# A change to a kernel

A Trainium2 kernel in raw Bass. Each change is traced through the code before it is run; then its result is given, and at the end why.

## The inputs

From the reference program:

~~~python
kernel_name = 'mk_sandwich_d1_jaxref_r2_a9e720'
_drawn_inputs = setup_inputs
def setup_inputs(seed: int=0):
    np.random.seed(seed)
    _w = jnp.asarray
    def _L0_attn_setup():
        import jax, jax.numpy as jnp
        import numpy as np
        H = 16
        W = 128
        NEG = -1000000000.0
        key = jax.random.key(seed)
        k1, k2 = jax.random.split(key)
        x = jax.random.normal(k1, (4, 2048, 512), dtype=jnp.float32)
        w_qkv = jax.random.normal(k2, (512, 1536), dtype=jnp.float32) * 0.02
        return {'x': x, 'w_qkv': w_qkv}
    _L0_attn_in = _L0_attn_setup()
    def _L0_ffn_setup():
        import jax, jax.numpy as jnp
        import numpy as np
        B, S, H, F, E = (8, 1024, 512, 2048, 8)
        INIT_LAMBDA = 0.2
        key = jax.random.key(seed)
        ks = jax.random.split(key, 12)
        std = 0.02
        return {'hidden_states': jax.random.normal(ks[0], (B, S, H), jnp.float32), 'gate_w1': jax.random.normal(ks[1], (H, H), jnp.float32) * 0.01, 'gate_b1': jnp.zeros((H,), jnp.float32), 'gate_w2': jax.random.normal(ks[2], (E, H), jnp.float32) * 0.01, 'gate_b2': jnp.full((E,), INIT_LAMBDA, jnp.float32), 'W1': jax.random.normal(ks[3], (F, H), jnp.float32) * std, 'b1': jax.random.normal(ks[4], (F,), jnp.float32) * std, 'W2': jax.random.normal(ks[5], (H, F), jnp.float32) * std, 'b2': jax.random.normal(ks[6], (H,), jnp.float32) * std, 'TW1': jax.random.normal(ks[7], (E, F, H), jnp.float32) * std, 'Tb1': jax.random.normal(ks[8], (E, F), jnp.float32) * std, 'TW2': jax.random.normal(ks[9], (E, H, F), jnp.float32) * std, 'Tb2': jax.random.normal(ks[10], (E, H), jnp.float32) * std}
    _L0_ffn_in = _L0_ffn_setup()
    _d = {'L0_attn_x': _L0_attn_in['x'], 'L0_attn_w_qkv': _L0_attn_in['w_qkv'], 'L0_ffn_gate_w1': _L0_ffn_in['gate_w1'], 'L0_ffn_gate_b1': _L0_ffn_in['gate_b1'], 'L0_ffn_gate_w2': _L0_ffn_in['gate_w2'], 'L0_ffn_gate_b2': _L0_ffn_in['gate_b2'], 'L0_ffn_W1': _L0_ffn_in['W1'], 'L0_ffn_b1': _L0_ffn_in['b1'], 'L0_ffn_W2': _L0_ffn_in['W2'], 'L0_ffn_b2': _L0_ffn_in['b2'], 'L0_ffn_TW1': _L0_ffn_in['TW1'], 'L0_ffn_Tb1': _L0_ffn_in['Tb1'], 'L0_ffn_TW2': _L0_ffn_in['TW2'], 'L0_ffn_Tb2': _L0_ffn_in['Tb2']}
    _x0 = _d['L0_attn_x']
    _d['L0_attn_x'] = jax.random.normal(jax.random.fold_in(jax.random.key(seed), 1), (4, 2048, 512), dtype=_x0.dtype)
    del _x0
    return _d
def setup_inputs(seed=0):
    import zlib
    import numpy as np
    out = dict(_drawn_inputs(seed))
    spreads = {'L0_ffn_gate_b1': (0.0, 0.737), 'L0_ffn_gate_b2': (0.20000000298023224, 0.2)}
    factors = {'L0_ffn_gate_w1': 3.548, 'L0_ffn_Tb1': 4.153, 'L0_ffn_Tb2': 2.72}
    for name, (base, spread) in spreads.items():
        noise = np.random.default_rng([zlib.crc32(name.encode()), seed]).standard_normal(out[name].shape)
        drawn = base * np.exp(spread * noise) if base else spread * noise
        out[name] = jnp.asarray(drawn.astype(out[name].dtype))
    for name, factor in factors.items():
        out[name] = (out[name] * factor).astype(out[name].dtype)
    return out
~~~

## The kernel

This version passes the check below. Parts that the changes do not touch are left out, as marked.

~~~python
from contextlib import ExitStack
import concourse.bass as bass
from concourse import mybir
ALU = mybir.AluOpType
ACT = mybir.ActivationFunctionType
AX_X = mybir.AxisListType.X
F32 = mybir.dt.float32
F32R = mybir.dt.float32r
P = 128
D = 512
HEADS = 16
E = D // HEADS
WIN = 128
BATCH, SEQ = 4, 2048
TOKENS = BATCH * SEQ
CH = 512
TILES = CH // P
CHUNKS = TOKENS // CH
EPS = 1e-5
QH = 4
QUADS = HEADS // QH
SCALE = float(E) ** -0.5
FF = 2048
EXPERTS = 8
RING = 8
# ... lines 26 to 34 left out
def phase_qkv(nc, x, w_qkv, qk_dram, v_dram):
    KD = D // P
    PAIRS = CHUNKS // 2
# ... lines 38 to 41 left out
    with ExitStack() as ctx:
        def sb(name, shape, dt):
            return ctx.enter_context(nc.sbuf_tensor("a_" + name, shape, dt))
        def sem(name):
            return nc.alloc_semaphore("a_" + name)
# ... lines 47 to 49 left out
        ident = sb("ident", [P, P], F32)
# ... lines 51 to 61 left out
        turn = [ctx.enter_context(nc.psum_tensor(f"a_turn{i}", [P, CH], F32)) for i in range(2)]
        acc = [ctx.enter_context(nc.psum_tensor(f"a_acc{i}", [P, CH], F32)) for i in range(BANKS)]
# ... lines 64 to 74 left out
        turned = sem("turned")
# ... lines 76 to 85 left out
        with nc.Block() as block:
            @block.sync
            def _(sp):
                def load_x(i, p):
                    src = x[rows(2 * i + p), :].rearrange("(t p) d -> p t d", p=P)
                    sp.dma_start(x_in[:, p], src).then_inc(x_loaded[p], 16)
                def store(i, p):
                    c = 2 * i + p
                    for g in range(QKG):
                        dst = qk_dram[:, g // QUADS, :, g % QUADS, rows(c)].rearrange("s f t -> f s t")
                        sp.wait_ge(qk_lo_done, QKG * (c + 1) + g + 1)
                        sp.dma_start(dst, qk[:, g % SLOTS].bitcast(F32)).then_inc(qk_stored[g % SLOTS], 16)
                    sp.wait_ge(v_done, TILES * (c + 2))
                    for q in range(QUADS):
                        dst = v_dram[q, rows(c), :].rearrange("(t p) e -> p t e", p=P)
                        src = v[:, p, :, q * QH * E:(q + 1) * QH * E]
                        sp.dma_start(dst, src).then_inc(v_stored[p], 16)
# ... lines 103 to 119 left out
                for p in range(2):
                    sp.wait_ge(v_stored[p], 16 * QUADS * (1 + PAIRS))
            @block.gpsimd
            def _(pool):
                pool.memset(ident[:, :], 0.0).then_inc(const_done, 1)
# ... lines 125 to 128 left out
                for s in range(SLOTS):
                    pool.sem_inc(qk_stored[s], 16)
                for p in range(2):
                    pool.sem_inc(v_stored[p], 16 * QUADS)
            @block.scalar
            def _(act):
                act.sem_inc(v_done, TILES)
# ... lines 136 to 139 left out
                def xt_block(c, p, k):
                    act.wait_ge(turned, KD * (c + 1) + k + 1)
                    act.activation(xt_hi[:, p, k, :], turn[k % 2][:, :], ACT.Copy).then_inc(xt_hi_done, 1)
                def qk_group(i, p, g):
# ... lines 144 to 146 left out
                    act.activation(qk[:, g % SLOTS, 0, :], acc[g % BANKS][:, :], ACT.Copy).then_inc(qk_hi_done, 1)
                def v_tile(i, p, t):
# ... lines 149 to 151 left out
                    act.activation(v[:, p, t, :], acc[(QKG + t) % BANKS][:, :],
                                   ACT.Copy).then_inc(v_done, 1)
# ... lines 154 to 164 left out
                for k in range(KD):
                    act.wait_ge(w_loaded[k], 16)
                    act.activation(w_hi[:, k, :], w_in[:, k, :], ACT.Copy).then_inc(w_hi_done, 1)
                for k in range(KD):
                    xt_block(0, 0, k)
                with act.Fori(0, PAIRS - 1) as i:
                    chunk(i, 0)
                    chunk(i, 1)
                chunk(PAIRS - 1, 0)
                chunk(PAIRS - 1, 1, last=True)
            @block.vector
            def _(dve):
                dve.sem_inc(qk_lo_done, QKG)
                dve.sem_inc(xt_lo_done, 2)
# ... lines 179 to 182 left out
                def normalise(i, p):
                    c = 2 * i + p
                    dve.wait_ge(std_done, c + 1)
                    dve.reciprocal(rstd[:, :], std[:, :]).then_inc(rstd_done, 1)
                    dve.wait_ge(rstd_done, c + 1)
                    for t in range(TILES):
                        last = dve.tensor_scalar(xn[:, p, t, :], x_in[:, p, t, :], moments[:, t, 0:1],
                                                 rstd[:, t:t + 1], ALU.subtract, ALU.mult)
                    last.then_inc(xn_done, 1)
# ... lines 192 to 199 left out
                def chunk(i, p, last=False):
# ... lines 201 to 204 left out
                    if not last:
                        normalise(i + p, 1 - p)
# ... lines 207 to 211 left out
                normalise(0, 0)
# ... lines 213 to 217 left out
                with dve.Fori(0, PAIRS - 1) as i:
                    chunk(i, 0)
                    chunk(i, 1)
                chunk(PAIRS - 1, 0)
                chunk(PAIRS - 1, 1, last=True)
            @block.tensor
            def _(pe):
                pe.sem_inc(turned, KD)
                pe.wait_ge(const_done, 3)
                def turn_block(c, p, k):
                    pe.wait_ge(xn_done, c + 1)
                    pe.wait_ge(xt_lo_done, KD * c + k + 1)
                    for t in range(TILES):
                        mm = pe.transpose(turn[k % 2][:, t * P:(t + 1) * P], xn[:, p, t, k * P:(k + 1) * P], ident[:, :])
                    mm.then_inc(turned, 1)
                def product(out, terms):
                    for n, (lhs, rhs) in enumerate(terms):
                        mm = pe.matmul(out, lhs, rhs, start=(n == 0), stop=(n == len(terms) - 1))
                    return mm
                def group(c, p, g):
# ... lines 238 to 249 left out
                    for k in range(KD):
                        if g < QKG:
                            hi, lo = (w[:, k, g * P:(g + 1) * P] for w in (w_hi, w_lo))
                            th, tl = (t[:, p, k, :] for t in (xt_hi, xt_lo))
                            terms += [(hi, th), (hi, tl), (lo, th)]
                        else:
                            t = g - QKG
                            hi, lo = (w[:, k, 2 * D:3 * D] for w in (w_hi, w_lo))
                            th, tl = (x[:, p, k, t * P:(t + 1) * P] for x in (xt_hi, xt_lo))
                            terms += [(th, hi), (th, lo), (tl, hi)]
                    product(acc[g % BANKS][:, :], terms).then_inc(acc_done, 1)
                def chunk(i, p, last=False):
                    c = 2 * i + p
                    for g in range(GROUPS):
                        group(c, p, g)
                        if QKG - KD <= g < QKG and not last:
                            turn_block(c + 1, 1 - p, g - (QKG - KD))
                for k in range(KD):
                    turn_block(0, 0, k)
                pe.wait_ge(w_lo_done, KD)
                with pe.Fori(0, PAIRS - 1) as i:
                    chunk(i, 0)
                    chunk(i, 1)
                chunk(PAIRS - 1, 0)
                chunk(PAIRS - 1, 1, last=True)
# ... lines 275 to 285 stand in the diff
        def psum(name, shape):
            return ctx.enter_context(nc.psum_tensor("b_" + name, shape, F32))
        def sem(name):
            return nc.alloc_semaphore("b_" + name)
        q_st = sb("q_st", [P, QH, SEQ], F32R)
        k_st = sb("k_st", [P, QH, SEQ], F32R)
# ... lines 292 to 393 stand in the diff
                pool.wait_ge(const_done, 1)
                pool.affine_select(out=ident[:, :], in_=ident[:, :], compare_op=ALU.not_equal, fill=1.0,
                                   base=0, pattern=[[-1, P]], channel_multiplier=1).then_inc(const_done, 1)
                pool.wait_ge(const_done, 2)
# ... lines 398 to 563 stand in the diff
    with ExitStack() as ctx:
        def sb(name, shape, dt):
            return ctx.enter_context(nc.sbuf_tensor("c_" + name, shape, dt))
        def sem(name):
            return nc.alloc_semaphore("c_" + name)
        w_hi = sb("w_hi", [P, KD, D], F32R)
        w_lo = sb("w_lo", [P, KD, D], F32R)
        b1 = sb("b1", [P, KD], F32)
        ident = sb("ident", [P, P], F32)
        eps = sb("eps", [P, 1], F32)
        unused = sb("unused", [P, 1], F32)
        att = sb("att", [P, 2, TILES, D], F32)
        x_in = sb("x_in", [P, 2, TILES, D], F32)
        x1 = sb("x1", [P, 2, TILES, D], F32)
        y = sb("y", [P, 2, TILES, D], F32)
        w_in = sb("w_in", [P, KD, D], F32)
        yt_hi = sb("yt_hi", [P, 2, KD, CH], F32R)
        yt_lo = sb("yt_lo", [P, 2, KD, CH], F32R)
# ... lines 582 to 586 left out
        turn = [ctx.enter_context(nc.psum_tensor(f"c_turn{i}", [P, CH], F32)) for i in range(KD)]
        acc = [ctx.enter_context(nc.psum_tensor(f"c_acc{i}", [P, CH], F32)) for i in range(KD)]
# ... lines 589 to 592 left out
        loaded = [sem(f"loaded{i}") for i in range(2)]
# ... lines 594 to 604 left out
        turned = sem("turned")
# ... lines 606 to 614 left out
        def steps(eng, step):
            step(-2, 1, lambda d: d == 3)
            step(-1, 0, lambda d: d >= 2)
            step(-1, 1, lambda d: d >= 1)
            with eng.Fori(0, PAIRS - 2) as i:
                step(i, 0, lambda d: True)
                step(i, 1, lambda d: True)
            step(PAIRS - 2, 0, lambda d: True)
            step(PAIRS - 2, 1, lambda d: d < 3)
            step(PAIRS - 1, 0, lambda d: d < 2)
            step(PAIRS - 1, 1, lambda d: d < 1)
        with nc.Block() as block:
            @block.sync
            def _(sp):
                for p in range(2):
                    sp.sem_inc(x1_stored[p], 16)
                    sp.sem_inc(yt_stored[p], 32)
                def load(c, p):
                    rows = slice(c * CH, (c + 1) * CH) if isinstance(c, int) else bass.ds(c * CH, CH)
                    for q in range(QUADS):
                        sp.dma_start(att[:, p, :, q * P:(q + 1) * P],
                                     o_dram[q, rows, :].rearrange("(t p) e -> p t e", p=P)).then_inc(loaded[p], 16)
                    sp.dma_start(x_in[:, p], x[rows, :].rearrange("(t p) d -> p t d", p=P)).then_inc(x_loaded[p], 16)
                def store_x1(i, p):
                    c, p, _ = ahead(i, p, 3)
                    rows = bass.ds(CH * c, CH)
                    sp.wait_ge(x1_done, TILES * (c + 1))
                    sp.dma_start(x1_dram[rows, :].rearrange("(t p) d -> p t d", p=P), x1[:, p]).then_inc(x1_stored[p], 16)
                def store_yt(i, p):
                    c, p, _ = ahead(i, p, 1)
                    cols = bass.ds(CH * c, CH)
                    sp.wait_ge(lo_done, KD * (c + 2))
                    sp.sem_inc(lo_seen, 1)
                    for dst, half in ((yh_dram, yt_hi), (yl_dram, yt_lo)):
                        sp.dma_start(dst[:, cols].rearrange("(k p) t -> p k t", p=P),
                                     half[:, p].bitcast(F32)).then_inc(yt_stored[p], 16)
                def step(i, p, has, more=True):
                    if has(3):
                        c = 2 * i + p
                        store_x1(i, p)
                        if more:
                            load(c + 5, (p + 5) % 2)
                    if has(1):
                        store_yt(i, p)
                load(0, 0)
                sp.dma_start(w_in[:, :, :], gate_w1.rearrange("(k p) n -> p k n", p=P)).then_inc(w_loaded, 16)
                sp.dma_start(b1[:, :], gate_b1).then_inc(w_loaded, 16)
                load(1, 1)
# ... lines 663 to 665 left out
                with sp.Fori(0, PAIRS - 3) as i:
                    step(i, 0, lambda d: True)
                    step(i, 1, lambda d: True)
                step(PAIRS - 3, 0, lambda d: True)
                load_ahead(sp)
                step(PAIRS - 3, 1, lambda d: True, more=False)
# ... lines 672 to 675 left out
                for p in range(2):
                    sp.wait_ge(x1_stored[p], 16 * (1 + PAIRS))
                    sp.wait_ge(yt_stored[p], 32 * (1 + PAIRS))
            @block.gpsimd
            def _(pool):
                pool.memset(ident[:, :], 0.0).then_inc(const_done, 1)
# ... lines 682 to 685 left out
                def add_x(i, p):
                    c, p, before = ahead(i, p, 3)
                    pool.wait_ge(x_loaded[p], 16 * (before + 1))
                    for t in range(TILES):
                        pool.wait_ge(att_done, TILES * c + t + 1)
                        pool.tensor_tensor(x1[:, p, t, :], x1[:, p, t, :], x_in[:, p, t, :], ALU.add).then_inc(x1_done, 1)
                def step(i, p, has):
                    if has(3):
                        add_x(i, p)
                steps(pool, step)
            @block.scalar
            def _(act):
                act.sem_inc(relu_done, KD)
                act.wait_ge(const_done, 3)
                act.activation(unused[:, :], eps[:, :], ACT.Sqrt).then_inc(table_ready, 1)
                def take_sqrt(c, which):
                    act.wait_ge(stats_done[which], c + 1)
                    act.activation(std[:, which, :], moments[:, which, :, 1], ACT.Sqrt,
                                   bias=eps[:, :]).then_inc(std_done[which], 1)
                def attention_tiles(i, p):
# ... lines 706 to 708 left out
                    for t in range(TILES):
                        act.activation(x1[:, p, t, :], att[:, p, t, :], ACT.Identity, bias=shift[:, t:t + 1],
                                       scale=rstd[:, 0, t:t + 1]).then_inc(att_done, 1)
                def high(i, p, k):
# ... lines 713 to 715 left out
                    act.wait_ge(turned, KD * c + k + 1)
                    act.activation(yt_hi[:, p, k, :], turn[k][:, :], ACT.Copy).then_inc(hi_done, 1)
# ... lines 718 to 721 left out
                def step(i, p, has):
                    c = 2 * i + p
                    if has(3):
                        take_sqrt(c + 3, 0)
                    if has(0):
                        relu(c, 0)
                    if has(1):
                        for k in range(KD):
                            high(i, p, k)
                    if has(3):
                        attention_tiles(i, p)
                    if has(0):
                        relu(c, 1)
                    if has(2):
                        take_sqrt(c + 2, 1)
                    if has(0):
                        for m in range(2, KD):
                            relu(c, m)
                    if isinstance(i, int) and i == -1 and p == 0:
                        split_weights()
# ... lines 742 to 784 left out
                def step(i, p, has):
                    if has(3):
                        take_stats(i, p, 0)
                        invert(i, p, 0)
                        make_shift()
                    if has(1):
                        for k in range(KD):
                            low(i, p, k)
                    if has(2):
                        take_stats(i, p, 1)
                        invert(i, p, 1)
                        make_y(i, p)
                    if isinstance(i, int) and i == -1 and p == 0:
                        split_weights()
# ... lines 799 to 804 left out
            def _(pe):
                pe.wait_ge(const_done, 3)
                def turn_block(i, p, k):
# ... lines 808 to 811 left out
                    for t in range(TILES):
                        mm = pe.transpose(turn[k][:, t * P:(t + 1) * P], y[:, p, t, k * P:(k + 1) * P], ident[:, :])
                    mm.then_inc(turned, 1)
                def gate(c, p, m):
# ... lines 816 to 819 left out
                    for k in range(KD):
# ... lines 821 to 824 left out
                        mm = pe.matmul(acc[m][:, :], w_lo[:, k, cols], yt_hi[:, p, k, :], start=False, stop=(k == KD - 1))
                    mm.then_inc(gate_done, 1)
                def step(i, p, has):
                    c = 2 * i + p
                    if has(0):
                        gate(c, p, 0)
                    if has(1):
                        for k in range(KD):
                            turn_block(i, p, k)
                    if has(0):
                        for m in range(1, KD):
                            gate(c, p, m)
# ... lines 837 to 839 left out
def mix_plan(units):
    first, last = [], []
# ... lines 842 to 851 left out
    total = BATCH * FF // P
# ... lines 853 to 875 left out
def expert_loader(mix_rows, ring, ring_loaded):
    def load(eng, i):
        n, part = divmod(i, EXPERTS + 1)
        eng.dma_start(ring[:, i % RING], mix_rows[n % (FF // P), part]).then_inc(ring_loaded[i % RING], 16)
    return load
def phase_ffn(nc, load_expert, ring, ring_loaded, w2g, gate_bias, small_loaded, b1, b2, tb1, tb2, gate_sum,
# ... lines 882 to 885 left out
    LOADS = EXPERTS + 1
    units = ffn_units()
    first, last, blocks, freed, upto, done = mix_plan(units)
    runs = [(u, q) for u in range(len(units)) for q in range(PER)]
    steps = [(r, s - first[r]) for r in range(len(runs)) for s in range(first[r], last[r] + 1)]
    STEPS, RUNS = len(steps), len(runs)
# ... lines 892 to 904 left out
        return sum(closes(i) for i in range(r))
    def prevs_to(r):
        return sum(not opens(i) for i in range(r + 1))
    def finished(s):
        return [n for n in sorted(done) if done[n] == s]
    with ExitStack() as ctx:
        def sb(name, shape, dt):
            return ctx.enter_context(nc.sbuf_tensor("e_" + name, shape, dt))
        def sem(name):
            return nc.alloc_semaphore("e_" + name)
        w_hi = sb("w_hi", [P, W_RING, 2 * D], F32R)
        w_lo = sb("w_lo", [P, W_RING, 2 * D], F32R)
        part = sb("part", [P, 2, 2 * D], F32)
# ... lines 918 to 930 left out
        ident = sb("ident", [EXPERTS, EXPERTS], F32)
# ... lines 932 to 941 left out
        hid = [ctx.enter_context(nc.psum_tensor(f"e_hid{i}", [P, CH], F32)) for i in range(4)]
        acc = [ctx.enter_context(nc.psum_tensor(f"e_acc{i}", [P, D], F32)) for i in range(TILES)]
# ... lines 944 to 965 left out
        rows_done = sem("rows_done")
# ... lines 967 to 970 left out
        norm_done = sem("norm_done")
        added = sem("added")
        rows_stored = sem("rows_stored")
        def tokens(r):
            return slice(chunk_of(r) * CH, (chunk_of(r) + 1) * CH)
        with nc.Block() as block:
# ... lines 977 to 1049 left out
            def _(pe):
                def gates():
                    pe.wait_ge(small_loaded, 32)
                    pe.wait_ge(sum_done, 1)
                    for k in range(KD):
                        mm = pe.matmul(hid[0][0:EXPERTS, 0:BATCH], w2g[:, k, :], b_sum[:, k, :], start=(k == 0), stop=(k == KD - 1))
                    mm.then_inc(g_psum, 1)
                    pe.wait_ge(const_done, 3)
                    for b in range(BATCH):
                        pe.wait_ge(g_wide_done, b + 1)
                        mm = pe.matmul(hid[1][:, b * EXPERTS:(b + 1) * EXPERTS], g_wide[:, b, :], ident[:, :], start=True, stop=True)
# ... lines 1061 to 1241 left out
def attention_and_mixed_ffn(nc, x, w_qkv, gate_w1, gate_b1, gate_w2, gate_b2, b1, b2, tb1, tb2, mix_rows, out):
    def scratch(name, shape):
        return nc.dram_tensor(name, shape, F32, kind="Internal").ap()
    qk_dram = scratch("qk_scratch", [2, 2, P, QUADS, TOKENS])
    v_dram = scratch("v_scratch", [QUADS, TOKENS, QH * E])
    o_dram = scratch("o_scratch", [QUADS, TOKENS, QH * E])
# ... lines 1248 to 1251 left out
    with ExitStack() as ctx:
# ... lines 1253 to 1256 left out
        w2g = ctx.enter_context(nc.sbuf_tensor("w2g", [P, D // P, EXPERTS], F32))
# ... lines 1258 to 1302 left out
~~~

## The check

Each version is built for the chip and then run in the instruction-level simulator with its race detector on. The run must end, and the outputs must be finite and agree with the reference within bounds. A version can fail by a data race, a semaphore race, a deadlock, NaN or inf, wrong values, a read of memory that it has not written, or a refusal by the build. The simulator fills memory that was never written with NaN and refuses most reads of bytes that still belong to an earlier tile. The race detector takes semaphore waits and drains, with what follows from them, as order. Queue order serves between TensorE's matmuls and transposes, except in the row-tile case below; on another engine it does not order a compute instruction's write after an earlier compute instruction's read, whatever the distance. It also counts as data races, when nothing orders them, two engines on one PSUM bank and 32-partition quadrant, reads included; two matmuls from different row tiles of one tiling mode into one bank and quadrant; and two Pool instructions in which different Q7 cores both read or both write the same 16 partitions, the cores being counted from each operand's start partition. A wait on an engine's compute instruction covers its earlier compute instructions. Most reads of SBUF or PSUM bytes last written under another tensor's name are refused, padding included.

## Change 1, to the kernel above

~~~diff
--- before.py
+++ after.py
@@ -275,11 +275,11 @@
 def phase_attention(nc, qk_dram, v_dram, o_dram):
     W = SEQ // WIN
     ROUNDS = QUADS * BATCH
+    HALF = W // 2
+    PAIRS = ROUNDS * HALF
     STACK = 3 * E
-    AHEAD, TURN_M, PV_LAG, OUT_LAG = 4, 3, 2, 3
-    FIRST, LAST = -AHEAD, OUT_LAG
-    RING = 4
-    LOADS = 6
+    AHEAD, LAG = 3, 2
+    RING = 8
     with ExitStack() as ctx:
         def sb(name, shape, dt):
             return ctx.enter_context(nc.sbuf_tensor("b_" + name, shape, dt))
@@ -292,102 +292,94 @@
         v_sb = sb("v_sb", [P, W, QH * E], F32)
         ones = sb("ones", [P, E], F32)
         probs = sb("probs", [P, RING, QH, 3 * WIN], F32)
-        neg_max = sb("neg_max", [P, 2, QH], F32)
-        max_rows = sb("max_rows", [QH, RING, WIN], F32R)
-        total = sb("total", [P, 2, QH, WIN], F32)
+        neg_max = sb("neg_max", [P, 2, 2, QH], F32)
+        max_rows = sb("max_rows", [2 * QH, 2, WIN], F32R)
+        total = sb("total", [P, 2, 2, QH, WIN], F32)
         ident = sb("ident", [P, P], F32)
-        out_t = sb("out_t", [P, 2, 2, WIN], F32)
-        inv_sum = sb("inv_sum", [P, 2, QH], F32)
-        out = sb("out", [P, 2, 4, QH * E], F32)
-        ps_score = psum("ps_score", [P, 2, 512])
-        ps_keys = [psum(f"ps_keys{i}", [P, 2, 512]) for i in range(2)]
-        ps_out = psum("ps_out", [P, 512])
-        ps_turn = psum("ps_turn", [P, 512])
+        inv_sum = sb("inv_sum", [P, 2 * WIN], F32)
+        out_t = sb("out_t", [P, 2, 2 * WIN], F32)
+        out = sb("out", [P, 2, 2, QH * E], F32)
+        ps_score = [psum(f"ps_score{i}", [P, 2, 512]) for i in range(2)]
+        ps_keys = [psum(f"ps_keys{i}", [P, 512]) for i in range(2)]
+        ps_out = psum("ps_out", [P, 4, WIN])
+        ps_turn = psum("ps_turn", [P, 4, WIN])
         const_done = sem("const_done")
-        loaded = [sem(f"loaded{i}") for i in range(4)]
+        q_loaded = [sem(f"q_loaded{i}") for i in range(4)]
+        k_loaded = [sem(f"k_loaded{i}") for i in range(4)]
         v_loaded = [sem(f"v_loaded{i}") for i in range(4)]
         scored = sem("scored")
         reduced = sem("reduced")
         max_turned = sem("max_turned")
         rows_done = sem("rows_done")
-        rows_landed = [sem(f"rows_landed{i}") for i in range(RING)]
+        rows_landed = [sem(f"rows_landed{i}") for i in range(2)]
         keys_done = sem("keys_done")
         exp_done = sem("exp_done")
-        pv_done = sem("pv_done")
         part_summed = sem("part_summed")
         summed = sem("summed")
+        pv_done = sem("pv_done")
+        inv_done = sem("inv_done")
+        norm_done = sem("norm_done")
+        out_turned = sem("out_turned")
         out_copied = sem("out_copied")
-        out_turned = sem("out_turned")
-        inv_done = sem("inv_done")
-        out_done = sem("out_done")
         out_stored = [sem(f"out_stored{i}") for i in range(2)]
         def span(w):
             return max(w - 1, 0), min(w + 2, W)
-        def steps(eng, step):
-            for j in range(FIRST, LAST):
-                step(0, j, lambda m: m >= 0)
-            with eng.Fori(0, ROUNDS - 1) as n:
-                for j in range(LAST, LAST + W):
-                    step(n, j, lambda m: True)
-            for j in range(LAST, LAST + W):
-                step(ROUNDS - 1, j, lambda m: m < W)
+        def there(g):
+            return 0 <= g < PAIRS
+        STEPS = range(-AHEAD, PAIRS + LAG + 1)
+        def threes(m):
+            return sum(0 < v % W < W - 1 for v in range(m + 1))
         with nc.Block() as block:
             @block.sync
             def _(sp):
-                for s in rows_landed:
-                    sp.sem_inc(s, 16)
-                def load(n, c, share=None):
-                    if isinstance(n, int):
-                        tokens = slice(n * SEQ + c * CH, n * SEQ + (c + 1) * CH)
-                    else:
-                        tokens = bass.ds(n * SEQ + c * CH, CH)
-                    parts = [(q_st, 0, 0), (q_st, 0, 1), (q_st, 0, 0), (k_st, 1, 0), (k_st, 1, 0), (k_st, 1, 1)]
-                    for part, (dst, which, half) in enumerate(parts):
-                        if share not in (None, part // 2):
-                            continue
-                        r = part % 3
-                        src = qk_dram[half, which].rearrange("f q t -> f (q t)")[:, tokens]
+                def tokens(n, c):
+                    return slice(n * SEQ + c * CH, n * SEQ + (c + 1) * CH)
+                def load_stack(n, c, dst, which, halves, loaded):
+                    for r, half in enumerate(halves):
+                        src = qk_dram[half, which].rearrange("f q t -> f (q t)")[:, tokens(n, c)]
                         sp.dma_start(dst[r * E:(r + 1) * E, :, c * CH:(c + 1) * CH].bitcast(F32),
                                      src.rearrange("(h e) t -> e h t", e=E)).then_inc(loaded[c], 16)
-                    if share in (None, 3):
-                        src = v_dram.rearrange("q t e -> (q t) e")[tokens, :].rearrange("(w p) e -> p w e", p=P)
-                        sp.dma_start(v_sb[:, c * 4:(c + 1) * 4, :], src).then_inc(v_loaded[c], 16)
-                def store(n, c):
-                    tokens = bass.ds(n * SEQ + c * CH, CH)
-                    dst = o_dram.rearrange("q t e -> (q t) e")[tokens, :].rearrange("(w p) e -> p w e", p=P)
-                    sp.wait_ge(out_done, 8 + W * n + 4 * c + 4)
-                    sp.dma_start(dst, out[:, c % 2]).then_inc(out_stored[c % 2], 16)
-                def step(n, j, there):
-                    if there(j + TURN_M):
-                        g = j + TURN_M
-                        sp.wait_ge(rows_done, W * n + g + 1)
-                        w = g % W
-                        sp.dma_start(q_st[STACK:STACK + 1, :, w * WIN:(w + 1) * WIN].bitcast(F32),
-                                     max_rows[:, g % RING, :].bitcast(F32)).then_inc(rows_landed[g % RING], 16)
-                    if 3 <= j < 7:
-                        if j == 3:
-                            sp.wait_ge(pv_done, 4 + W * n)
-                        load(n, 3, j - 3)
-                    for c in range(3):
-                        if 7 + 4 * c <= j < 11 + 4 * c and there(W):
-                            if j == 7 + 4 * c:
-                                sp.wait_ge(pv_done, 4 + W * n + 4 * c + 5)
-                            load(n + 1, c, j - 7 - 4 * c)
-                        if j == 7 + 4 * c:
-                            store(n, c)
-                for c in range(3):
-                    load(0, c)
-                for j in range(FIRST, LAST):
-                    step(0, j, lambda m: m >= 0)
-                with sp.Fori(0, ROUNDS - 1) as n:
-                    for j in range(LAST, LAST + W):
-                        step(n, j, lambda m: True)
-                    store(n, 3)
-                for j in range(LAST, LAST + W):
-                    step(ROUNDS - 1, j, lambda m: m < W)
-                store(ROUNDS - 1, 3)
+                def load_q(n, c):
+                    load_stack(n, c, q_st, 0, (0, 1, 0), q_loaded)
+                def load_k(n, c):
+                    load_stack(n, c, k_st, 1, (0, 0, 1), k_loaded)
+                def load_v(n, c):
+                    src = v_dram.rearrange("q t e -> (q t) e")[tokens(n, c), :].rearrange("(w p) e -> p w e", p=P)
+                    sp.dma_start(v_sb[:, c * 4:(c + 1) * 4, :], src).then_inc(v_loaded[c], 16)
+                def store(g):
+                    sp.wait_ge(out_copied, g + 1)
+                    dst = o_dram.rearrange("q t e -> (q t) e")[2 * WIN * g:2 * WIN * (g + 1), :].rearrange("(w p) e -> p w e", p=P)
+                    sp.dma_start(dst, out[:, g % 2]).then_inc(out_stored[g % 2], 16)
+                def row(g):
+                    sp.wait_ge(rows_done, g + 1)
+                    w = 2 * (g % HALF)
+                    for i in range(2):
+                        sp.dma_start(q_st[STACK:STACK + 1, :, (w + i) * WIN:(w + i + 1) * WIN].bitcast(F32),
+                                     max_rows[QH * i:QH * (i + 1), g % 2, :].bitcast(F32)).then_inc(rows_landed[g % 2], 16)
+                for c in range(4):
+                    load_k(0, c)
+                    load_q(0, c)
+                for c in range(4):
+                    load_v(0, c)
+                for T in STEPS:
+                    n, c = divmod((T - 2) // 2, 4)
+                    if T >= 2 and T % 2 == 0 and n + 1 < ROUNDS:
+                        sp.wait_ge(keys_done, 8 * T)
+                        load_k(n + 1, c)
+                    n, c = divmod((T - 3) // 2, 4)
+                    if T >= 3 and T % 2 == 1 and n + 1 < ROUNDS:
+                        sp.wait_ge(keys_done, 8 * (T - 1) + 4)
+                        load_q(n + 1, c)
+                    n, c = divmod((T - 5) // 2, 4)
+                    if T >= 5 and T % 2 == 1 and n + 1 < ROUNDS:
+                        sp.wait_ge(pv_done, T - 2)
+                        load_v(n + 1, c)
+                    if there(T - LAG - 1):
+                        store(T - LAG - 1)
+                    if there(T + AHEAD - 1):
+                        row(T + AHEAD - 1)
                 for s in out_stored:
-                    sp.wait_ge(s, 16 * (1 + 2 * ROUNDS))
+                    sp.wait_ge(s, 16 * (PAIRS // 2))
             @block.gpsimd
             def _(pool):
                 pool.memset(ident[:, :], 0.0).then_inc(const_done, 1)
@@ -398,166 +390,194 @@
                 pool.memset(ones[:, :], 1.0).then_inc(const_done, 1)
                 pool.wait_ge(const_done, 3)
                 pool.memset(k_st[STACK:STACK + 1, :, :].bitcast(F32), 1.0).then_inc(const_done, 1)
-                for s in out_stored:
-                    pool.sem_inc(s, 16)
-                def sum_weights(n, m):
+                def parts(m):
                     w = m % W
                     lo, hi = span(w)
-                    parts = [probs[:, kb % RING, :, (w - span(kb)[0]) * WIN:(w - span(kb)[0] + 1) * WIN]
-                             for kb in range(lo, hi)]
-                    pool.wait_ge(exp_done, 2 + 2 * (W * n + m - w + lo + 2))
-                    pool.wait_ge(pv_done, W * n + m + 3)
-                    first = pool.tensor_tensor(total[:, m % 2], parts[0], parts[1], ALU.add)
-                    first.then_inc(part_summed if len(parts) > 2 else summed, 1)
-                    if len(parts) > 2:
-                        pool.wait_ge(exp_done, 2 + 2 * (W * n + m - w + hi))
-                        pool.wait_ge(part_summed, (W - 2) * (n + m // W) + w)
-                        pool.tensor_tensor(total[:, m % 2], total[:, m % 2], parts[2], ALU.add).then_inc(summed, 1)
-                def step(n, j, there):
-                    if there(j - PV_LAG):
-                        sum_weights(n, j - PV_LAG)
-                steps(pool, step)
+                    return [probs[:, (m - w + kb) % RING, :, (w - span(kb)[0]) * WIN:(w - span(kb)[0] + 1) * WIN]
+                            for kb in range(lo, hi)]
+                def first_two(g, i):
+                    m = 2 * g + i
+                    lo, hi = span(m % W)
+                    p = parts(m)
+                    pool.wait_ge(exp_done, QH * (m - m % W + lo + 2))
+                    if g >= 2:
+                        pool.wait_ge(pv_done, g - 1)
+                    add = pool.tensor_tensor(total[:, g % 2, i], p[0], p[1], ALU.add)
+                    add.then_inc(part_summed if len(p) > 2 else summed, 1)
+                def third(g, i):
+                    m = 2 * g + i
+                    lo, hi = span(m % W)
+                    p = parts(m)
+                    if len(p) > 2:
+                        pool.wait_ge(exp_done, QH * (m - m % W + hi))
+                        pool.wait_ge(part_summed, threes(m))
+                        pool.tensor_tensor(total[:, g % 2, i], total[:, g % 2, i], p[2], ALU.add).then_inc(summed, 1)
+                for g in range(PAIRS):
+                    first_two(g, 0)
+                    first_two(g, 1)
+                    third(g, 0)
+                    third(g, 1)
             @block.tensor
             def _(pe):
-                pe.sem_inc(pv_done, 4)
-                pe.sem_inc(max_turned, 2)
                 pe.wait_ge(const_done, 4)
-                def score(n, m, h):
+                def score(g, s):
+                    i, pair = divmod(s, 2)
+                    m = 2 * g + i
                     w = m % W
                     lo, hi = span(w)
-                    if h == 0 and w in (0, 3, 7, 11):
-                        pe.wait_ge(loaded[(w + 1) // 4], 16 * LOADS * (n + m // W + 1))
-                    pe.wait_ge(reduced, QH * (W * n + m) + h + 1)
-                    mm = pe.matmul(ps_score[:, h % 2, 0:(hi - lo) * WIN], q_st[0:STACK, h, w * WIN:(w + 1) * WIN],
-                                   k_st[0:STACK, h, lo * WIN:hi * WIN], start=True, stop=True)
+                    n, y = g // HALF, 4 * g + s
+                    if s == 0 and g % HALF == 0:
+                        pe.wait_ge(k_loaded[0], 48 * (n + 1))
+                    if s == 0 and g % 2 == 0:
+                        pe.wait_ge(q_loaded[g % HALF // 2], 48 * (n + 1))
+                    if s == 2 and g % 2 == 1 and g % HALF != HALF - 1:
+                        pe.wait_ge(k_loaded[g % HALF // 2 + 1], 48 * (n + 1))
+                    if y >= 2:
+                        pe.wait_ge(reduced, y - 1)
+                    for a in range(2):
+                        h = 2 * pair + a
+                        mm = pe.matmul(ps_score[y % 2][:, a, 0:(hi - lo) * WIN], q_st[0:STACK, h, w * WIN:(w + 1) * WIN],
+                                       k_st[0:STACK, h, lo * WIN:hi * WIN], start=True, stop=True)
                     mm.then_inc(scored, 1)
-                def keys(n, m, pair):
-                    w = m % W
+                def keys(g, x):
+                    i, h = divmod(x, QH)
+                    w = (2 * g + i) % W
                     lo, hi = span(w)
-                    if pair == 0:
-                        for u in ([w] if w == 0 else []) + ([w + 1] if w + 1 < W else []):
-                            g = m - w + u
-                            pe.wait_ge(rows_landed[g % RING], 16 * (W // RING * n + g // RING + 2))
-                    pe.wait_ge(exp_done, 2 * (W * n + m) + pair + 1)
+                    if x == 0 and g % HALF == 0:
+                        pe.wait_ge(rows_landed[g % 2], 32 * (g // 2 + 1))
+                    if x == QH and g % HALF != HALF - 1:
+                        pe.wait_ge(rows_landed[(g + 1) % 2], 32 * ((g + 1) // 2 + 1))
+                    x += 8 * g
+                    if x >= 2:
+                        pe.wait_ge(exp_done, x - 1)
+                    pe.matmul(ps_keys[x % 2][:, 0:(hi - lo) * WIN], k_st[0:STACK + 1, h, w * WIN:(w + 1) * WIN],
+                              q_st[0:STACK + 1, h, lo * WIN:hi * WIN], start=True, stop=True).then_inc(keys_done, 1)
+                def turn_max(g):
+                    pe.wait_ge(reduced, 4 * g + 4)
+                    turned = g - (AHEAD - 1) - LAG
+                    if turned > 0:
+                        pe.wait_ge(out_copied, turned)
+                    pe.transpose(ps_turn[0:2 * QH, 0, :], neg_max[:, g % 2].rearrange("p w h -> p (w h)"), ident[:, :])\
+                      .then_inc(max_turned, 1)
+                def values(g):
+                    n, half = g // HALF, g % HALF
+                    if half == 0:
+                        pe.wait_ge(v_loaded[0], 16 * (n + 1))
+                    if g % 2 == 1 and half != HALF - 1:
+                        pe.wait_ge(v_loaded[half // 2 + 1], 16 * (n + 1))
+                    pe.wait_ge(exp_done, 8 * (g + 1) + (QH if half != HALF - 1 else 0))
+                    if g >= 1:
+                        pe.wait_ge(norm_done, g)
                     for i in range(2):
-                        h = 2 * pair + i
-                        mm = pe.matmul(ps_keys[pair][:, i, 0:(hi - lo) * WIN], k_st[0:STACK + 1, h, w * WIN:(w + 1) * WIN],
-                                       q_st[0:STACK + 1, h, lo * WIN:hi * WIN], start=True, stop=True)
-                    mm.then_inc(keys_done, 1)
-                def turn_max(n, m):
-                    pe.wait_ge(out_done, 8 + W * n + m - TURN_M - OUT_LAG)
-                    pe.wait_ge(reduced, QH * (W * n + m + 1) + 2)
-                    pe.transpose(ps_turn[0:QH, 0:P], neg_max[:, m % 2, :], ident[:, :]).then_inc(max_turned, 1)
-                def values(n, m):
-                    w = m % W
-                    lo, hi = span(w)
-                    pe.wait_ge(exp_done, 2 + 2 * (W * n + m - w + hi))
-                    pe.wait_ge(out_copied, W * n + m + 1)
-                    if w in (0, 3, 7, 11):
-                        pe.wait_ge(v_loaded[(w + 1) // 4], 16 * (n + m // W + 1))
-                    for kb in range(lo, hi):
-                        col = (w - span(kb)[0]) * WIN
+                        m = 2 * g + i
+                        w = m % W
+                        lo, hi = span(w)
+                        for kb in range(lo, hi):
+                            col = (w - span(kb)[0]) * WIN
+                            for h in range(QH):
+                                pe.matmul(ps_out[h * E:(h + 1) * E, i, :], v_sb[:, kb, h * E:(h + 1) * E],
+                                          probs[:, (m - w + kb) % RING, h, col:col + WIN],
+                                          start=(kb == lo), stop=(kb == hi - 1), skip_group_check=True)
+                def sums(g):
+                    for i in range(2):
+                        pe.wait_ge(summed, 2 * g + i + 1)
                         for h in range(QH):
-                            pe.matmul(ps_out[h * E:(h + 1) * E, 0:WIN], v_sb[:, kb, h * E:(h + 1) * E],
-                                      probs[:, kb % RING, h, col:col + WIN],
-                                      start=(kb == lo), stop=(kb == hi - 1), skip_group_check=True)
-                def sums(n, m):
-                    pe.wait_ge(summed, W * n + m + 1)
-                    for h in range(QH):
-                        mm = pe.matmul(ps_out[h * E:(h + 1) * E, WIN:2 * WIN], ones[:, :], total[:, m % 2, h, :],
-                                       start=True, stop=True, skip_group_check=True)
+                            mm = pe.matmul(ps_out[h * E:(h + 1) * E, 2 + i, :], ones[:, :], total[:, g % 2, i, h, :],
+                                           start=True, stop=True, skip_group_check=True)
                     mm.then_inc(pv_done, 1)
-                def turn_out(n, m, after_max):
-                    if after_max:
-                        pe.wait_ge(rows_done, W * n + m + OUT_LAG + TURN_M + 1)
-                    else:
-                        pe.wait_ge(out_done, 8 + W * n + m)
-                    pe.wait_ge(out_copied, 2 + W * n + m)
-                    for part in range(2):
-                        mm = pe.transpose(ps_turn[:, part * P:(part + 1) * P], out_t[:, m % 2, part, :], ident[:, :])
+                def turn_out(g):
+                    pe.wait_ge(norm_done, g + 1)
+                    pe.wait_ge(rows_done, min(g + LAG + AHEAD, PAIRS))
+                    if g >= 1:
+                        pe.wait_ge(out_copied, g)
+                    for i in range(2):
+                        mm = pe.transpose(ps_turn[:, 1 + i, :], out_t[:, g % 2, i * WIN:(i + 1) * WIN], ident[:, :])
                     mm.then_inc(out_turned, 1)
-                def step(n, j, there):
-                    if there(j):
-                        keys(n, j, 0)
-                    if there(j + AHEAD):
-                        score(n, j + AHEAD, 0)
-                    if there(j):
-                        keys(n, j, 1)
-                    if there(j + AHEAD):
-                        score(n, j + AHEAD, 1)
-                    if there(j + TURN_M):
-                        turn_max(n, j + TURN_M)
-                    if there(j - PV_LAG):
-                        values(n, j - PV_LAG)
-                    if there(j + AHEAD):
-                        score(n, j + AHEAD, 2)
-                    if there(j - OUT_LAG):
-                        turn_out(n, j - OUT_LAG, there(j + TURN_M))
-                    if there(j + AHEAD):
-                        score(n, j + AHEAD, 3)
-                    if there(j - PV_LAG):
-                        sums(n, j - PV_LAG)
-                steps(pe, step)
+                for T in STEPS:
+                    for s in range(2):
+                        if there(T + AHEAD):
+                            score(T + AHEAD, s)
+                    for x in range(2):
+                        if there(T):
+                            keys(T, x)
+                    if there(T - LAG):
+                        values(T - LAG)
+                        sums(T - LAG)
+                    if there(T + AHEAD - 1):
+                        turn_max(T + AHEAD - 1)
+                    for x in range(2, 4):
+                        if there(T):
+                            keys(T, x)
+                    for s in range(2, 4):
+                        if there(T + AHEAD):
+                            score(T + AHEAD, s)
+                    for x in range(4, 8):
+                        if there(T):
+                            keys(T, x)
+                    if there(T - LAG):
+                        turn_out(T - LAG)
             @block.scalar
             def _(act):
-                act.sem_inc(exp_done, 2)
-                act.sem_inc(out_copied, 1)
-                def weights(n, m, pair):
-                    w = m % W
-                    lo, hi = span(w)
-                    if pair == 0:
-                        act.wait_ge(pv_done, W * n + m + 2)
-                    act.wait_ge(keys_done, 2 * (W * n + m) + pair + 1)
-                    act.activation(probs[:, w % RING, 2 * pair:2 * pair + 2, 0:(hi - lo) * WIN],
-                                   ps_keys[pair][:, :, 0:(hi - lo) * WIN], ACT.Exp, scale=SCALE).then_inc(exp_done, 1)
-                def copy_out(n, m):
-                    act.wait_ge(pv_done, 4 + W * n + m + 1)
-                    act.activation(out_t[:, m % 2].rearrange("p a q -> p (a q)"), ps_out[:, 0:2 * WIN],
-                                   ACT.Copy).then_inc(out_copied, 1)
-                def step(n, j, there):
-                    for pair in range(2):
-                        if there(j):
-                            weights(n, j, pair)
-                    if there(j - PV_LAG):
-                        copy_out(n, j - PV_LAG)
-                steps(act, step)
+                def weights(g, x):
+                    i, h = divmod(x, QH)
+                    m = 2 * g + i
+                    lo, hi = span(m % W)
+                    if x == 0 and g >= 3:
+                        act.wait_ge(pv_done, g - 2)
+                    x += 8 * g
+                    act.wait_ge(keys_done, x + 1)
+                    act.activation(probs[:, m % RING, h, 0:(hi - lo) * WIN], ps_keys[x % 2][:, 0:(hi - lo) * WIN],
+                                   ACT.Exp, scale=SCALE).then_inc(exp_done, 1)
+                def copy_out(g):
+                    act.wait_ge(out_turned, g + 1)
+                    if g >= 2:
+                        act.wait_ge(out_stored[g % 2], 16 * (g // 2))
+                    act.activation(out[:, g % 2].rearrange("p w e -> p (w e)"),
+                                   ps_turn[:, 1:3, :].rearrange("p w e -> p (w e)"), ACT.Copy).then_inc(out_copied, 1)
+                for T in STEPS:
+                    for x in range(2):
+                        if there(T):
+                            weights(T, x)
+                    if there(T - LAG - 1):
+                        copy_out(T - LAG - 1)
+                    for x in range(2, 8):
+                        if there(T):
+                            weights(T, x)
             @block.vector
             def _(dve):
-                dve.sem_inc(reduced, 2)
-                dve.sem_inc(out_done, 8)
-                def reduce(n, m, h):
-                    w = m % W
-                    lo, hi = span(w)
-                    if h == 0:
-                        dve.wait_ge(max_turned, W * n + m + 1)
-                    dve.wait_ge(scored, QH * (W * n + m) + h + 1)
-                    dve.tensor_reduce(neg_max[:, m % 2, h:h + 1], ps_score[:, h % 2, 0:(hi - lo) * WIN],
+                def reduce(g, s):
+                    i, pair = divmod(s, 2)
+                    lo, hi = span((2 * g + i) % W)
+                    y = 4 * g + s
+                    if s == 0 and g >= 2:
+                        dve.wait_ge(max_turned, g - 1)
+                    dve.wait_ge(scored, y + 1)
+                    dve.tensor_reduce(neg_max[:, g % 2, i, 2 * pair:2 * pair + 2], ps_score[y % 2][:, :, 0:(hi - lo) * WIN],
                                       AX_X, ALU.max, negate=True).then_inc(reduced, 1)
-                def copy_rows(n, m):
-                    dve.wait_ge(rows_landed[m % RING], 16 * (W // RING * n + m // RING + 1))
-                    dve.wait_ge(max_turned, 2 + W * n + m + 1)
-                    dve.tensor_copy(max_rows[:, m % RING, :], ps_turn[0:QH, 0:P]).then_inc(rows_done, 1)
-                def normalise(n, m):
-                    w = m % W
-                    dve.wait_ge(out_turned, W * n + m + 1)
-                    sums = ps_turn[:, P:2 * P].rearrange("p (h e) -> p h e", h=QH)[:, :, 0]
-                    dve.reciprocal(inv_sum[:, m % 2, :], sums).then_inc(inv_done, 1)
-                    dve.wait_ge(inv_done, W * n + m + 1)
-                    if w % 4 == 0:
-                        dve.wait_ge(out_stored[w // 4 % 2], 16 * (2 * (n + m // W) + w // 8 + 1))
-                    dve.tensor_tensor(out[:, w // 4 % 2, w % 4, :].rearrange("p (h e) -> p h e", h=QH),
-                                      ps_turn[:, 0:P].rearrange("p (h e) -> p h e", h=QH),
-                                      inv_sum[:, m % 2, :].unsqueeze(2).to_broadcast([P, QH, E]),
-                                      ALU.mult).then_inc(out_done, 1)
-                def step(n, j, there):
-                    for h in range(QH):
-                        if there(j + AHEAD):
-                            reduce(n, j + AHEAD, h)
-                        if h == 1 and there(j + TURN_M):
-                            copy_rows(n, j + TURN_M)
-                    if there(j - OUT_LAG):
-                        normalise(n, j - OUT_LAG)
-                steps(dve, step)
+                def copy_rows(g):
+                    if g >= 2:
+                        dve.wait_ge(rows_landed[g % 2], 32 * (g // 2))
+                    dve.wait_ge(max_turned, g + 1)
+                    dve.tensor_copy(max_rows[:, g % 2, :], ps_turn[0:2 * QH, 0, :]).then_inc(rows_done, 1)
+                def normalise(g):
+                    dve.wait_ge(pv_done, g + 1)
+                    dve.reciprocal(inv_sum[:, :], ps_out[:, 2:4, :].rearrange("p w q -> p (w q)")).then_inc(inv_done, 1)
+                    dve.wait_ge(inv_done, g + 1)
+                    if g >= 2:
+                        dve.wait_ge(out_turned, g - 1)
+                    dve.tensor_tensor(out_t[:, g % 2, :], ps_out[:, 0:2, :].rearrange("p w q -> p (w q)"), inv_sum[:, :],
+                                      ALU.mult).then_inc(norm_done, 1)
+                for T in STEPS:
+                    for s in range(2):
+                        if there(T + AHEAD):
+                            reduce(T + AHEAD, s)
+                    if there(T - LAG):
+                        normalise(T - LAG)
+                    if there(T + AHEAD - 1):
+                        copy_rows(T + AHEAD - 1)
+                    for s in range(2, 4):
+                        if there(T + AHEAD):
+                            reduce(T + AHEAD, s)
 def phase_gate(nc, x, gate_w1, gate_b1, o_dram, x1_dram, yh_dram, yl_dram, gate_sum, load_ahead):
     KD = D // P
     PAIRS = CHUNKS // 2
~~~

### Trace

1. The diff, hunk by hunk.
   - Constants: `HALF` = 8, `PAIRS` = 128, `AHEAD, LAG = 3, 2`, `RING = 8`; the looped pipeline becomes unrolled `STEPS` = -3..130, two windows per step.
   - Buffers: `neg_max`, `max_rows`, `total`, `out_t`, `inv_sum`, `out` reshaped; `probs` has 8 slots; `inv_sum` is single.
   - PSUM: `ps_score` 2×2 banks, `ps_keys` 2×1, `ps_out` 1, `ps_turn` 1.
   - Semaphores: `loaded` is split in q and k, `norm_done` is new, and most initial `sem_inc` calls are removed.
   - SP: new loads, row copies and stores.
   - Pool: `first_two` and `third` replace `sum_weights`.
   - PE, ACT, DVE: new waits throughout; normalising moves before the output transpose.

2. Space. PSUM is 4+2+1+1 = 8 banks, which is exactly full. In SBUF the printed attention buffers are about 32+32+8+48+8+2+2+1+1 KiB, near 135 KiB; the outer buffers are not printed, so no total is formed.

3. Score and reduce. Score `y` uses `ps_score[y % 2]` and waits `reduced >= y - 1`, meaning reductions 0..y-2 are done. At y=2 it waits for 1, reduction 0. `reduce` waits `scored >= y + 1`, and `neg_max[:, g % 2]` is reused after `max_turned >= g - 1`, turn g-2. Both hold.

4. Does `ps_turn` see two engines at once? `turn_max(g)` waits `reduced >= 4g + 4`. `reduce(g,3)` follows `copy_rows(g-1)` on DVE, so that read is covered. It also waits `out_copied >= g - 4`; the last `turn_out` before it on PE is that of g-5 (step g-3), so the ACT read of that is covered. `turn_out(g)` waits `rows_done >= g + 5`, and the last `turn_max` by then was g+4. After g=127 `min(..., PAIRS)` caps the count. `copy_rows` waits `max_turned >= g + 1`, which lies behind the ACT copy. The bank alternates cleanly.

5. Row copies. `copy_rows(g)` waits `rows_landed[g % 2] >= 32*(g // 2)`, the landing of g-2 (two DMAs of 16). `keys` waits for row g+1 at x=4, or row g at a round's start. At g=8 that is `32*5` on slot 0, met by rows 0,2,4,6,8. Because a slot's next two DMAs start only after the landing of the previous two was waited for, increments of different rows do not mix; the Trainium skill's DMA page requires the full count for data to have landed, and the full count is used.

6. Reloads. Chunk c of k for round n+1 is at T = 8n+2c+2, waiting `keys_done >= 8T`: keys through window 4c+3, the last that use it; the scores that use it came earlier on PE. Chunk c of q is at T = 8n+2c+3, waiting `8*(T-1)+4`: through window 4c+4, whose halo reaches 4c+3. Chunk c of v is at T = 8n+2c+5, waiting `pv_done >= T - 2`, pair 8n+2c+2, which contains window 4c+4. Consumers wait on `k_loaded`, `q_loaded` and `v_loaded` at the first window that touches the chunk (window 4c-1 for k and v). All match.

7. `probs` reuse. `weights(g, x)`, over x = 0 to 7, overwrites windows 2g-8 and 2g-7, last used by window 2g-6 in pair g-3. `pv_done >= g - 2` covers that pair on PE, and Pool too if `sums` truly waited for Pool's adds. That condition needs the `summed` count to be tested.

8. Does `summed >= 2g + i + 1` mean that `total[:, g % 2, i]` is finished? Pool runs, for each g, `first_two(g, 0)`, `first_two(g, 1)`, `third(g, 0)`, `third(g, 1)`. `first_two` increments `part_summed if len(p) > 2 else summed`.
   - g=0: w=0 has two parts, w=1 three. `first_two(0,0)` makes summed 1, `third(0,1)` makes it 2. Right.
   - g=1: w=2,3, both three parts. `third(1,0)` gives 3, `third(1,1)` gives 4. Right.
   - g=7: w=14 has span (13,16), three parts; w=15 has span (14,16), two parts. Before this pair summed is 14. `first_two(7,0)` raises `part_summed`. `first_two(7,1)` raises `summed` to 15. Only then does `third(7,0)` add the third part and raise it to 16.

9. The consumer: `sums(7)` with i=0 has `pe.wait_ge(summed, 2 * g + i + 1)`, value 15. It is met by `first_two(7,1)`, which wrote `total[:, 1, 1]`. PE then reads `total[:, 1, 0, h, :]` while `third(7,0)` is still to write `total[:, 1, 0]`.

10. Can another wait close that gap? `values(7)` waits `exp_done >= 64`; `first_two(7,1)` waits 4*(14+2) = 64 and `third(7,0)` waits 4*16 = 64, so no later event separates them. `norm_done >= 7` concerns pair 6. `part_summed` is waited on only by Pool itself. The wait for 16 comes only at i=1, after the four i=0 matmuls. A wait on `first_two(7,1)` covers earlier Pool instructions, and `third(7,0)` is a later one. Nothing orders PE's read with Pool's write. It recurs at every g with g % 8 = 7.

11. Is it instead a semaphore race? The increments 15 and 16 are both from Pool, whose queue is FIFO per core, so which one meets 15 is settled by issue order. The defect is that the count names the wrong tile. The unordered pair is a memory read and write.

12. Remaining places. `inv_sum` is single: `reciprocal(g+1)` waits `pv_done >= g + 2`, behind `values(g+1)` waiting `norm_done >= g + 1`, so the earlier read is ordered. `ps_out` alternates through `pv_done` and `norm_done`. `out_t` reuse waits `out_turned >= g - 1`; `out` reuse waits `out_stored`. `normalise` takes one tensor from PSUM and one from SBUF, which is legal. In `ps_out`, each start clears bits only after the previous group of that quadrant has finished. For progress, SP's `store(T-3)` needs ACT step T, whose keys need row T, issued at SP step T-2; no cycle appears.

13. Weighing. Most handshakes close. The `summed` order at pair 7 leaves a Pool write to `total[:, 1, 0]` and four PE reads of it unordered. This holds on every schedule, since no wait joins them, and it is met in the first round. If the read goes first, window 14's denominator also lacks one key block, but the race comes first. The forecast is a data race.

Verdict before the run: it fails with a data race (chance of passing: 3 in 100).

### Result

The version failed with a data race.

~~~text
RaceCondition: Single-core race (core 0)
READ(b_total) without proper synchronization with prior op WRITE(b_total) which is Pool instruction #43, but this READ is only synchronized with Pool instructions through #42.
Prior Instruction I-3108 :  PL TensorTensor wait:S[b_part_summed]>=14 out=[dt.float32@b_total_set+1024:[[2048, 128], [1, 512]]] in=[dt.float32@b_total_set+1024:[[2048, 128], [1, 512]], dt.float32@b_probs_set+10752:[[12288, 128], [384, 4], [1, 128]]] op=AluOpType.add  update:S[b_summed]++1
Current Instruction I-5116 :  PE Matmult wait:S[b_summed]>=15 out=[dt.float32@b_ps_out_set+256:[[512, 32], [1, 128]]] in=[dt.float32@b_total_set+1024:[[2048, 128], [1, 128]], dt.float32@b_ones_set:[[32, 128], [1, 32]]] start_tensor_calc=True stop_tensor_calc=True tile_size=(128, 32) tile_position=(0, 0) 
~~~

## Trying a fix

Steps 8 to 10 found this fault. Pool #43, I-3108, is `third(7, 0)`, waiting `b_part_summed` >= 14 and writing `total` at offset 1024; I-5116 is `sums(7)` with i=0, released at `b_summed` >= 15 by #42, `first_two(7, 1)`. The repair must increment `summed` in window order.

~~~diff
--- before.py
+++ after.py
@@ -414,8 +414,7 @@
                         pool.tensor_tensor(total[:, g % 2, i], total[:, g % 2, i], p[2], ALU.add).then_inc(summed, 1)
                 for g in range(PAIRS):
-                    first_two(g, 0)
-                    first_two(g, 1)
-                    third(g, 0)
-                    third(g, 1)
+                    for i in range(2):
+                        first_two(g, i)
+                        third(g, i)
             @block.tensor
             def _(pe):
~~~

Window 14 now raises `summed` to 15 in `third(7, 0)`, before `first_two(7, 1)` raises it to 16, and every round repeats this order. `threes(m)` equals the increments made before each third addition. `third(g, 0)` and `first_two(g, 1)` need the same `exp_done` count inside a round, so no new cycle arises. Buffers and totals stay unchanged. The remaining risk is a second fault hidden behind the first, though the other handshakes close on recount. Chance of passing: 88 in 100.

The patched version passed the check.

The pass confirms that window-ordered increments close the race; the patched version was not run on a chip. The cause's "must" is false: a wait of `sums` for `2 * g + 2` before its first matmul would serve too. The patch adds more order than needed: in six of a round's eight pairs (`g % HALF` 1 to 6) `first_two(g, 1)` now stands behind the waits of `third(g, 0)`, which gives up the interleave there.

## Why change 1 failed

A wait for a count that an engine's compute instructions raise covers its compute instructions up to the one that met it, and not a later one on the same engine; this is the rule in the message. The kernel before the change finished both adds of a window before the next window, so its count matched. A chip would be exposed too: the Trainium skill calls unsynchronised engine access to the same memory a real hazard (not run).

The trace in hindsight. The forecast was right: step 8's run of pair 7, with step 9's wait, decided it. Step 10's `exp_done` values, 64 in all three places, recount correctly.

One wording is false. Step 1 says that "most initial `sem_inc` calls are removed"; the change removes all of them from the attention phase.

One number in step 4 is also false: it says that `min(..., PAIRS)` caps the count "After g=127". `turn_out(g)` asks for `min(g + LAG + AHEAD, PAIRS)`, and g + 5 passes 128 from g=124 on, while g=127 is the last pair. From there the wait is for all 128 rows, so the step's conclusion stands.

The build reached simulation, which settles the space doubt of step 2. The patched version's pass supports the handshakes of steps 3 to 7 and 12 in the simulator, and no second fault showed.

To carry over. When a change interleaves the work of two tiles that share one counting semaphore, list the increments in issue order for all tiles, above all those that take a shorter path, such as edge windows, and check that no waited value is reached before the last instruction of the tile it stands for.
